# A change to a kernel

A Trainium2 kernel in raw Bass. Each change is traced through the code before it is run; then its result is given, and at the end why.

## The inputs

The reference program's inputs, by name, type and shape:

~~~text
x: float32 [8, 512, 512]
ctx_2048: float32 [8, 64, 512]
mask_BxS2_ik0: int32 [8, 64]
g_xattn: float32 [1]
g_ffn: float32 [1]
L0_xattn_Wq: float32 [512, 512]
L0_xattn_bq: float32 [512]
L0_xattn_Wk: float32 [512, 512]
L0_xattn_bk: float32 [512]
L0_xattn_Wv: float32 [512, 512]
L0_xattn_bv: float32 [512]
L0_xattn_Wo: float32 [512, 512]
L0_xattn_bo: float32 [512]
L0_xattn_ln_gamma: float32 [512]
L0_xattn_ln_beta: float32 [512]
L0_xattn_residual_scale: float32 []
L0_ffn_gate_w: float32 [2048, 512]
L0_ffn_gate_b: float32 [2048]
L0_ffn_val_w: float32 [2048, 512]
L0_ffn_val_b: float32 [2048]
L0_ffn_out_w: float32 [512, 2048]
L0_ffn_out_b: float32 [512]
~~~

## The kernel

This version passes the check below. Parts that the changes do not touch are left out, as marked.

~~~python
import math
from contextlib import ExitStack
import concourse.bass as bass
from concourse import mybir
F32 = mybir.dt.float32
F16 = mybir.dt.float16
BF16 = mybir.dt.bfloat16
I32 = mybir.dt.int32
ALU = mybir.AluOpType
ACT = mybir.ActivationFunctionType
AX = mybir.AxisListType.X
P = 128
# ... lines 13 to 19 left out
HALF = 1536.0
# ... lines 21 to 26 left out
ROUND = 12582912.0 + 0x6600
class Signal:
    def __init__(self, sem, per, first=0):
        self.sem, self.per, self.first = sem, per, first
    def count(self, row, n):
        return (row - self.first) * self.per + n
def build(nc, x, ctx_in, mask, g_x, g_f, Wq, bq, Wk, bk, Wv, bv, Wo, bo, ln_g, ln_b, res_scale,
          gate_w, gate_b, val_w, val_b, out_w, out_b, out):
    B, S, D = x.shape
    T = ctx_in.shape[1]
    F = gate_w.shape[0]
    NH = 16
    HD = D // NH
    KC = D // P
    FC = F // P
    NT = S // P
    CW = 512
    NCH = F // CW
# ... lines 45 to 50 left out
    with es:
        es.enter_context(nc.allow_non_contiguous_dma(reason="small tables"))
        def sb(name, shape, dt=F32):
            return es.enter_context(nc.sbuf_tensor(name, shape, dt))
        def sem(name):
            return es.enter_context(nc.semaphore(name))
        def per_row(name, per, first=0):
            return Signal(sem(name), per, first)
        k_dram = nc.dram_tensor("k_scratch", [P, 2 * KC, B, T], F16, kind="Internal").ap()
        bias_dram = nc.dram_tensor("bias_scratch", [PARTS, 2, F], BF16, kind="Internal").ap()
        v_dram = nc.dram_tensor("v_scratch", [BT, D], F32, kind="Internal").ap()
        ternary = sb("ternary", [P, 3 * KC * F], F16)
# ... lines 63 to 74 left out
        k_cut = area(3).bitcast(F16).rearrange("p (two n) -> p two n", two=2)
# ... lines 76 to 81 left out
        q_parts = room(6).bitcast(F16).rearrange("p (j s) -> p j s", j=NPAIR)
        def high_low(n):
            both = room(n).bitcast(F16).rearrange("p (two k s) -> p two k s", two=2, k=KC)
# ... lines 85 to 87 left out
        cT_both, hT_both = (room(n).bitcast(F16).rearrange("p (k s) -> p k s", k=2 * KC) for n in (7, 8))
# ... lines 89 to 91 left out
        xq32 = room(11)[:, 0:D]
        c_tok = room(11)[:, 2 * D:].rearrange("p (t d) -> p t d", t=2)
        q_whole = c_tok
        hidT = [r.bitcast(F16).rearrange("p (k n) -> p k n", k=FC) for r in (room(2)[:, 0:2 * D], room(3)[:, 2 * D:])]
        hid16 = room(2)[:, 2 * D:].bitcast(F16)
# ... lines 97 to 104 left out
        wq_hi, wq_lo, wo_hi, wo_lo = (sb(n, [P, KC, D], F16) for n in ("wq_hi", "wq_lo", "wo_hi", "wo_lo"))
# ... lines 106 to 109 left out
        unused_abs = valb_b[:, :].bitcast(F16)
        x0 = [xa[:, 0, :], xa[:, 1, :], room(4)[:, 0:D], room(4)[:, D:2 * D]]
        row_max_at = sb("row_max", [1, 5])
        unused_abs_out_w = room(4)[:, 0:2 * D].bitcast(F16)
# ... lines 114 to 126 left out
        kcur = sb("kcur", [P, 2 * NPAIR, 2 * T], F16)
        vcur = sb("vcur", [P, NPAIR, 2 * HD + 2])
        den_inv = sb("den_inv", [P, NT, NH])
        delta = sb("delta", [P, D])
# ... lines 131 to 136 stand in the diff
        ones = sb("ones", [P, P])
        bq_c = sb("bq_c", [P, KC])
# ... lines 139 to 163 left out
        round_c = sb("round_c", [P, 3])
# ... lines 165 to 173 left out
        xscale = sb("xscale", [P, NT])
# ... lines 175 to 180 left out
        psum = es.enter_context(nc.psum_tensor("psum", [P, 8 * CW], F32))
        bank = [psum[:, i * CW:(i + 1) * CW] for i in range(8)]
        psG, psV, psA = bank[0:2], bank[2:4], bank[4:6]
        psT, psO = bank[6], bank[7]
        psPV = psum[:, 4 * CW:6 * CW].rearrange("p (j n) -> p j n", j=NPAIR)
        psPV_first = [psum[:, i * CW:(i + 2) * CW].rearrange("p (j n) -> p j n", j=NPAIR) for i in (0, 2)]
        def half(b):
            return b[:, :].bitcast(F16)
        row_bank, all_max = psT[0:1, P:2 * P], psT[:, 0:5]
        def first_c_bank(t):
            return psA[1] if t % 2 else psT
        def low(ap):
            return ap.bitcast(F16).rearrange("p (n two) -> p n two", two=2)[:, :, 0]
# ... lines 194 to 225 left out
        s_met_sp, s_met_dve, s_met_pool = (sem(f"{e}_waits_met") for e in ("sync", "vector", "pool"))
# ... lines 227 to 273 left out
        xs_ready = per_row("x_scales", NT)
        iv_ready = per_row("inverse_scales", NT)
        iv_part = per_row("inverse_scale_part", NT * PARTS)
# ... lines 277 to 284 stand in the diff
        vb_ready = per_row("val_biased", NT * BIASED_BY_VECTOR)
        hid_ready = per_row("hidden_ready", NT * NCH)
# ... lines 287 to 295 left out
        iT_ready = per_row("inverse_rows_ready", NT)
# ... lines 297 to 303 left out
        def wait(eng, signal, row, n):
            value = signal.count(row, n)
            if isinstance(value, int) and value <= 0:
                return
            eng.wait_ge(signal.sem, value)
        def wait_alone(eng, met, signal, row, n):
            wait(eng, signal, row, n)
            eng.sem_inc(met, 1)
# ... lines 312 to 325 left out
        def ahead(row, t, n):
            return row + (t + n) // NT, (t + n) % NT
# ... lines 328 to 336 left out
        SETUP_BANKS = 4
        IN_TURN = [(name, k) for name in ("wk", "wv", "ctx", "keys", "values", "wq", "wo") for k in range(KC)]
# ... lines 339 to 344 left out
        def _(sp):
# ... lines 346 to 354 left out
            def normed_x(row, t):
                last, u = ahead(row, t, -2)
                wait_alone(sp, s_met_sp, lo_ready, last, u + 1)
                sp.dma_start(xa[:, t % 2, :], x[row, t * P:(t + 1) * P, :]).then_inc(xa_loaded[t % 2].sem, 16)
            def load_keys(row):
                if row is not FIRST + 1:
                    wait_alone(sp, s_met_sp, sc_done, row - 1, NPAIR)
# ... lines 362 to 368 left out
            def residual_x(row, t):
                last, u = ahead(row, t, -2)
                wait_alone(sp, s_met_sp, x1_ready, last, u + 1)
                sp.dma_start(xres[:, t % 2, :], x[row, t * P:(t + 1) * P, :]).then_inc(xt_loaded[t % 2].sem, 16)
            def hidden_T(row, t):
                last, u = ahead(row, t, -2)
                wait_alone(sp, s_met_sp, o_done, last, u + 1)
                for h in range(2):
                    wait_alone(sp, s_met_sp, h16_ready, row, 2 * t + h + 1)
                    sp.dma_start_transpose(hidT[t % 2][:, h * FC // 2:(h + 1) * FC // 2, :],
                                           hid16[:, h * F // 2:(h + 1) * F // 2]).then_inc(hidT_loaded.sem, 16)
            def h_T(row, t):
                if t == 0:
# ... lines 382 to 387 stand in the diff
                wait_alone(sp, s_met_sp, cl_ready, row, t + 1)
                sp.dma_start_transpose(cT_both[:, :, t * P:(t + 1) * P], both16[t % 2]).then_inc(cT_loaded[t % 2].sem, 16)
# ... lines 390 to 396 left out
            def body(b, prev, ffn, att, pre):
                a, c = b + 1, b + 2
                if b is FIRST:
# ... lines 400 to 407 left out
                    normed_x(1, 3)
                    sp.wait_ge(s_wtr, 4)
# ... lines 410 to 415 stand in the diff
                    h_T(1, 3)
                    for t in range(2):
# ... lines 418 to 423 left out
                for t in range(NT):
                    if pre and t == 0 and (prev or not ffn):
                        for u in range(2):
                            normed_x(c, u)
                    if t < 2 and ffn:
                        residual_x(b, t + 2)
                    if t >= 2 and att:
                        residual_x(a, t - 2)
                    if t == 0 and att:
# ... lines 433 to 436 left out
                        wait_alone(sp, s_met_sp, pv_done, a - 1, NT)
# ... lines 438 to 441 left out
                    if prev if t == 0 else ffn:
                        hidden_T(*ahead(b, t, -1))
                    if pre and t in (1, 2):
# ... lines 445 to 455 stand in the diff
                wait_alone(sp, s_met_sp, y_ready, b, t + 1)
# ... lines 457 to 516 left out
        def _(pool):
# ... lines 518 to 524 left out
            G.tensor_copy(eye16[:], eye[:]).then_inc(s_eye, 1)
# ... lines 526 to 544 left out
            def update_start(row, t):
                if row is FIRST + 1 and t == 0:
                    pool.wait_ge(s_tanh, 2)
                wait(pool, xt_loaded[t % 2], row, 16 * (t // 2 + 1))
                G.tensor_tensor(xres[:, t % 2, :], xres[:, t % 2, :], beta_b[:], ALU.add).then_inc(xres_ready.sem, 1)
# ... lines 550 to 556 stand in the diff
                whole, left = inv[:, 0, :], inv[:, 1, :]
                parts = inv_cols[:, t % 2, 0:2 * PARTS * PARTS].rearrange("p (g i j) -> p g i j", g=2, j=PARTS)
# ... lines 559 to 569 left out
            def update_resid(row, t):
# ... lines 571 to 573 left out
                G.tensor_tensor(resid[:, t, :], x1, outb_b[:], ALU.add).then_inc(res_ready.sem, 1)
            def result(row, t):
                wait(pool, ys_ready, row, t + 1)
                G.tensor_tensor(resid[:, t, :], resid[:, t, :], y_part[:, t % 2, :], ALU.add).then_inc(y_ready.sem, 1)
# ... lines 578 to 585 left out
            def body(b, prev, ffn, att, pre):
# ... lines 587 to 602 left out
                if att:
# ... lines 604 to 606 left out
                for t in range(NT):
                    update = att if t == NT - 1 else ffn
                    if update:
                        update_start(*ahead(b, t, 1))
                    if pre:
                        ln1_root(c, t)
                    if prev if t < 2 else ffn:
                        result(*ahead(b, t, -2))
                    attend = att and t == 2
                    if attend:
                        c_low(a, 0)
                    if pre and t == 3:
                        h_low(c, 2)
                    if update:
                        root(*ahead(b, t, 1), 1)
                    if attend:
                        c_low(a, 1)
                    if update:
                        update_inverse(*ahead(b, t, 1))
                    if attend:
                        c_low(a, 2)
                    if update:
                        update_resid(*ahead(b, t, 1))
                    if attend:
                        c_low(a, 3)
                    if pre and t != 2:
# ... lines 633 to 660 left out
        def _(act):
            A = nc.scalar
            def sum_abs(n, c):
# ... lines 664 to 666 left out
                A.activation(unused_abs_out_w if n == 2 else unused_abs, raw_w[n][c], ACT.Abs,
                             accum_out=wsum[:, n, c:c + 1]).then_inc(s_wabs, 1)
            def round_w(n, c):
                act.wait_ge(s_wrec, n + 1)
                A.activation(raw_w[n][c], raw_w[n][c], ACT.Identity, scale=wrec[:, n:n + 1],
                             bias=round_c[:, 0:1]).then_inc(s_wround, 1)
            def weight_copy(n, g):
                act.wait_ge(s_wtr, W_GROUPS * n + g + 1)
                A.activation(weight_T(n, g), half(gate_val_w_bank(n, g)).rearrange("p (k n) -> p k n", k=2), ACT.Identity,
                             bias=round_c[:, 1:2]).then_inc(s_wcopy, 1)
            def norm(row, t):
                wait(act, sh1, row, t + 1)
                tile = x0[t] if row is FIRST + 1 else xa[:, t % 2, :]
                A.activation(tile, tile, ACT.Identity, scale=rstd[:, 0, t:t + 1],
                             bias=shift1[:, t:t + 1]).then_inc(h_ready.sem, 1)
            def first_h_high(t):
                act.wait_ge(s_h0_tr, t + 1)
                A.copy(hT_hi[:, :, t * P:(t + 1) * P],
                       psA[t % 2].rearrange("p (k n) -> p k n", k=KC)).then_inc(s_h0_hi, 1)
            def h_high(row, t):
# ... lines 687 to 695 left out
                A.copy(both16[t % 2][:, 0:D], xa[:, t % 2, :]).then_inc(hi_ready.sem, 1)
            def body(b, prev, ffn, att, pre):
                a, c = b + 1, b + 2
                def silu(t, n):
                    if ffn and not prev and (t, n) == (1, 0):
                        act.wait_ge(s_wtr, 2 * W_GROUPS + 2)
                    wait(act, g_done, b, NCH * t + n + 1)
                    A.activation(gs[:, t % 2, n * CW:(n + 1) * CW], psG[n % 2], ACT.Silu,
                                 scale=dequant[:, t, 0:1]).then_inc(silu_done.sem, 1)
                def quant(row, t):
                    wait(act, hs_ready, row, t + 1)
                    for h in range(2):
# ... lines 708 to 721 stand in the diff
                    older, u = ahead(row, t, -2)
                    wait(act, y_ready, older, u + 1)
                    A.activation(y_part[:, t % 2, :], psO, ACT.Identity,
                                 scale=oscale[:, t:t + 1]).then_inc(ys_ready.sem, 1)
                def hidden_codes(row, t, h):
                    cols = slice(h * F // 2, (h + 1) * F // 2)
                    if h == 0:
                        last, u = ahead(row, t, -1)
                        wait(act, hidT_loaded, last, 16 * 2 * (u + 1))
                    if ffn and not prev and (t, h) == (0, 0):
                        act.wait_ge(s_wtr, 2 * W_GROUPS + 4)
                    wait(act, hq_ready, row, 2 * t + h + 1)
                    A.activation(hid16[:, cols], gs[:, t % 2, cols], ACT.Identity,
                                 bias=round_c[:, 2:3]).then_inc(h16_ready.sem, 1)
                def query(m):
# ... lines 737 to 747 left out
                    A.activation(whole, psA[(m + 1) % 2][:], ACT.Identity, scale=down_q[:, 0:1],
                                 bias=bq_c[:, m:m + 1]).then_inc(qT_ready.sem, 1)
                    wait(act, qT_ready, a, m + 1)
                    A.copy(q_parts[0:P // 2, 2 * m, :], whole[0:P // 2, :])
                    A.copy(q_parts[P // 2:, 2 * m + 1, :], whole[P // 2:, :]).then_inc(qh_ready.sem, 1)
                def exps(js):
                    for j in js:
# ... lines 755 to 757 left out
                        A.activation(probs[:, j, :], psA[(j + 1) % 2][:], ACT.Exp, scale=scur[:, 0:1],
                                     bias=scur[:, 1:2]).then_inc(p_ready.sem, 1)
                def c_high(t):
                    if b is FIRST:
                        act.wait_ge(s_c0_tr, t + 1)
                        A.copy(cT_hi[:, :, t * P:(t + 1) * P],
# ... lines 764 to 767 left out
                    elif pre:
# ... lines 769 to 772 left out
                    A.copy(both16[t % 2][:, 0:D], c_tok[:, t % 2, :]).then_inc(ch_ready.sem, 1)
                def first_row():
# ... lines 775 to 791 left out
                    c_high(2)
                    c_high(3)
# ... lines 794 to 800 stand in the diff
                    h_high(1, 2)
                    h_high(1, 3)
# ... lines 803 to 820 left out
                for t in range(NT):
                    last = ahead(b, t, -1)
                    down = prev if t == 0 else ffn
# ... lines 824 to 839 stand in the diff
                            round_w(2, n - 1)
                        if ffn and not prev and (t, n) == (1, 0):
                            round_w(2, W_CHUNKS - 1)
                        if att and t == 2 and n:
                            c_high(n - 1)
                        if down and n in (CODES_AT, CODES_AT + 1):
                            hidden_codes(*last, n - CODES_AT)
                        if pre and n == 1:
                            norm(c, t)
# ... lines 849 to 860 stand in the diff
                        inverse_rows(*ahead(b, t, 1))
                    if att and t == 2:
                        c_high(NT - 1)
                    if ffn and not prev and t == 0:
                        round_w(2, 2)
                    result_first = attend or not att
                    end = ffn and not att and t == NT - 1
                    if ffn and not result_first:
                        quant(b, t)
                    if down and not end:
                        result(*last)
                    if ffn and result_first and not end:
                        quant(b, t)
            def copy(name, k, dst):
                act.wait_ge(s_pe, TURN[name, k] + 1)
                A.copy(dst[:, k, :], turn_bank(name, k)).then_inc(s_free_act, 1)
            def high(name, n, k, hi):
                act.wait_ge(s_up, n + 1)
                act.wait_ge(s_pe, TURN[name, k] + 1)
                A.activation(hi[:, k, :], turn_bank(name, k), ACT.Identity, scale=up[:, n:n + 1]).then_inc(s_hi, 1)
            def keys(m):
                act.wait_ge(s_pe, TURN["keys", m] + 1)
                A.activation(kv_raw[:, (m // 2 + 1) % 2, m % 2 * D:(m % 2 + 1) * D], turn_bank("keys", m),
                             ACT.Identity, bias=bk_c[:, m:m + 1]).then_inc(s_kraw, 1)
# ... lines 885 to 906 left out
            A.activation(tanh_x[:], gates[:, 0:1], ACT.Tanh)
            A.activation(tanh_f[:], gates[:, 1:2], ACT.Tanh).then_inc(s_tanh, 1)
            def values(r):
                act.wait_ge(s_pe, TURN["values", r] + 1)
                A.copy(v_raw[r // 2][:, r % 2 * D:(r % 2 + 1) * D], turn_bank("values", r)).then_inc(s_free_act, 1)
# ... lines 912 to 917 left out
            A.activation(gamma_b[:], gamma_b[:], ACT.Identity, scale=tanh_x[:, 0:1])
            A.activation(beta_b[:], beta_b[:], ACT.Identity, scale=tanh_x[:, 0:1])
            A.activation(outb_b[:], outb_b[:], ACT.Identity, scale=tanh_f[:, 0:1]).then_inc(s_tanh, 1)
            act.wait_ge(s_up, 4)
            A.activation(k_cut[:, 0, :], kT_all, ACT.Identity, scale=up[:, 3:4]).then_inc(s_khi, 1)
# ... lines 923 to 930 left out
            for q in (2, 3):
                cols = slice(q * QUARTER, (q + 1) * QUARTER)
                A.activation(last_hidden[:, cols], last_hidden[:, cols], ACT.Identity, scale=hscale[:, NT - 1:NT],
                             bias=round_c[:, 0:1]).then_inc(s_end_q[1], 1)
            for q in (2, 3):
                act.wait_ge(s_end_tr[1], q - 1)
                A.activation(hidT[(NT - 1) % 2][:, q * KC:(q + 1) * KC, :].rearrange("p k n -> p (k n)"),
                             half(bank[q])[:, 0:QUARTER], ACT.Identity,
                             bias=round_c[:, 1:2]).then_inc(s_end_T[1], 1)
        @block.vector
        def _(dve):
# ... lines 942 to 952 left out
            def weight_sum(n):
                dve.wait_ge(s_wabs, W_CHUNKS * (n + 1))
                V.tensor_reduce(wsum1[:, n:n + 1], wsum[:, n, :], AX, ALU.add).then_inc(s_wsum, 1)
# ... lines 956 to 969 left out
            def weight_clip(n, c):
                dve.wait_ge(s_wround, sum(g <= (n, c) for g in ROUNDED_BY_SCALAR))
                V.tensor_scalar(raw_w[n][c], raw_w[n][c], ROUND + 1.0, ROUND - 1.0, ALU.min,
                                ALU.max).then_inc(s_wclip, 1)
            def weight_copy(n, g):
# ... lines 975 to 978 left out
                src = half(out_w_bank(g) if n == 2 else gate_val_w_bank(n, g))
# ... lines 980 to 985 left out
                V.tensor_scalar(dst, src, -HALF, None, ALU.add).then_inc(s_wcopy_v, 1)
# ... lines 987 to 996 left out
            def x_stats_var(row, t):
                wait(dve, ag1, row, t + 1)
                V.tensor_scalar(var_e[:, 0, t:t + 1], mv[:, t, 0, 1:2], EPS, None, ALU.add).then_inc(ve1.sem, 1)
# ... lines 1000 to 1019 left out
            def body(b, prev, ffn, att, pre):
                a, c = b + 1, b + 2
                def hidden(t, n):
                    part = gs[:, t % 2, n * CW:(n + 1) * CW]
                    wait(dve, v_done, b, NCH * t + n + 1)
                    if n < BIASED_BY_VECTOR:
                        if not prev and (t, n) == (0, 0):
                            dve.wait_ge(s_vbias, 16)
                        V.scalar_tensor_tensor(out=psV[n % 2], in0=psV[n % 2], scalar=dequant[:, t, 1:2],
                                               in1=valb_b[:, n * CW:(n + 1) * CW],
                                               op0=ALU.mult, op1=ALU.add).then_inc(vb_ready.sem, 1)
                        wait(dve, vb_ready, b, BIASED_BY_VECTOR * t + n + 1)
                        wait(dve, silu_done, b, NCH * t + n + 1)
                        V.tensor_tensor(part, psV[n % 2], part, ALU.mult).then_inc(hid_ready.sem, 1)
                        return
                    wait(dve, silu_done, b, NCH * t + n + 1)
                    V.scalar_tensor_tensor(out=part, in0=psV[n % 2], scalar=dequant[:, t, 1:2], in1=part,
                                           op0=ALU.mult, op1=ALU.mult).then_inc(hid_ready.sem, 1)
                def hidden_max(t, h):
                    wait(dve, hid_ready, b, NCH * t + 2 * h + 2)
                    V.tensor_reduce(hmax[:, t, h:h + 1], gs[:, t % 2, h * F // 2:(h + 1) * F // 2], AX, ALU.max,
                                    apply_absolute_value=True).then_inc(hm_ready.sem, 1)
                def hidden_scale(t):
# ... lines 1043 to 1045 left out
                    wait(dve, hg_ready, b, t + 1)
                    V.reciprocal(hr[:, t:t + 1], hg[:, t:t + 1]).then_inc(hr_ready.sem, 1)
# ... lines 1048 to 1057 stand in the diff
                        wait(dve, wo_done, row, t + 1)
                        V.bn_stats(stats[:, t, 1, :], psA[0]).then_inc(ln_stat.sem, 1)
                    pre_last = pre and update and tx >= 2
                    pre = pre and not pre_last
                    if pre:
                        x_stats_start(c, tx)
                    if update:
                        wait_alone(dve, s_met_dve, ln_stat, row, n)
                        V.bn_aggr(mv[:, t, 1, :], stats[:, t, 1, :]).then_inc(ln_ag.sem, 1)
                    if pre:
                        x_stats_mean(c, tx)
                    if update:
                        wait(dve, ln_ag, row, n)
                        V.tensor_scalar(var_e[:, 1, t:t + 1], mv[:, t, 1, 1:2], rs_down2[:, 0:1], EPS, ALU.mult,
                                        ALU.add).then_inc(ln_ve.sem, 1)
                    if pre:
                        x_stats_var(c, tx)
                    if update:
                        last, u = ahead(row, t, -1)
                        wait(dve, res_ready, last, u + 1)
# ... lines 1078 to 1081 left out
                def new_x(row, t):
# ... lines 1083 to 1085 left out
                    V.scalar_tensor_tensor(out=x1, in0=delta[:], scalar=rstd[:, 1, t:t + 1], in1=xres[:, t % 2, :],
                                           op0=ALU.mult, op1=ALU.add).then_inc(x1_ready.sem, 1)
                def x1_stats(row, t):
# ... lines 1089 to 1094 left out
                    V.tensor_scalar(var_e[:, 2, t:t + 1], mv[:, t, 2, 1:2], EPS, None, ALU.add).then_inc(ln_ve.sem, 1)
                def input_scale(row, t):
                    last, u = ahead(row, t, -1)
                    wait(dve, xq_ready, last, u + 1)
                    V.tensor_scalar(x1c, x1, mv[:, t, 2, 0:1], None, ALU.subtract).then_inc(xc_ready.sem, 1)
                    wait(dve, xc_ready, row, t + 1)
                    V.tensor_reduce(xmax[:, t:t + 1], x1c, AX, ALU.max,
# ... lines 1102 to 1108 left out
                    if b is not FIRST:
                        V.tensor_scalar(dequant[:, t, :], deq[:, 0:2], xg[:, t:t + 1], None, ALU.mult)
# ... lines 1111 to 1116 stand in the diff
                    V.tensor_scalar(both, both, EXP_HI, EXP_LO, ALU.min, ALU.max).then_inc(p_clip.sem, 1)
                def attention_out(t):
# ... lines 1119 to 1122 left out
                    last, u = ahead(a, t, -2)
# ... lines 1124 to 1127 left out
                    else:
                        wait(dve, cl_ready, last, u + 1)
# ... lines 1130 to 1139 left out
                def first_row():
# ... lines 1141 to 1162 left out
                    new_x(0, 0)
                    x1_stats(0, 0)
# ... lines 1165 to 1170 stand in the diff
                    V.tensor_scalar(dequant[:, 0, :], deq[:, 0:2], xg[:, 0:1], None, ALU.mult).then_inc(s_const, 1)
                    x_stats(1, 3)
                    weight_copy(0, 1)
                    weight_copy(0, 3)
# ... lines 1175 to 1181 stand in the diff
                    weight_copy(0, 7)
                    weight_clip(1, 1)
# ... lines 1184 to 1189 left out
                out_w_now = ffn and not prev
                for t in range(NT):
                    nxt, last = ahead(b, t, 1), ahead(b, t, -1)
                    update = att if t == NT - 1 else ffn
                    down = prev if t == 0 else ffn
                    if ffn and t == NT - 1:
# ... lines 1196 to 1198 left out
                    else:
                        statistics(update, pre, *nxt, t)
                    for n in range(NCH):
# ... lines 1202 to 1204 left out
                        if ffn and (t < NT - 1 or n):
# ... lines 1206 to 1208 left out
                        if att and t == 2:
# ... lines 1210 to 1221 left out
                        if n == (1 if ffn and t == NT - 1 else 0):
                            if update:
                                new_x(*nxt)
                            if pre:
# ... lines 1226 to 1229 left out
                        if n == 1:
                            if update:
# ... lines 1232 to 1248 stand in the diff
                        hidden_scale(t)
# ... lines 1250 to 1257 stand in the diff
                        q_low(a, KC - 1)
                    if att and t == 1:
# ... lines 1260 to 1281 left out
            def clean(y, src, one):
                V.tensor_scalar(y, src, FMAX, LIM, ALU.is_gt, ALU.mult)
                then(V.tensor_scalar(one, src, -FMAX, -LIM, ALU.is_lt, ALU.mult))
                then(V.tensor_tensor(y, y, one, ALU.add))
# ... lines 1286 to 1370 left out
            for q in (0, 1):
                cols = slice(q * QUARTER, (q + 1) * QUARTER)
                V.tensor_scalar(last_hidden[:, cols], last_hidden[:, cols], hscale[:, NT - 1:NT], ROUND, ALU.mult,
                                ALU.add).then_inc(s_end_q[0], 1)
            for q in (0, 1):
                dve.wait_ge(s_end_tr[0], q + 1)
                V.tensor_scalar(hidT[(NT - 1) % 2][:, q * KC:(q + 1) * KC, :].rearrange("p k n -> p (k n)"),
                                half(bank[q])[:, 0:QUARTER], -HALF, None, ALU.add).then_inc(s_end_T[0], 1)
            for i, (t, cols) in enumerate(END_PIECES):
# ... lines 1380 to 1384 left out
                V.scalar_tensor_tensor(out=resid[:, t, cols], in0=(psO if t == NT - 2 else psA[0])[:, cols],
                                       scalar=oscale[:, t:t + 1], in1=resid[:, t, cols], op0=ALU.mult,
                                       op1=ALU.add).then_inc(s_end_y, 1)
        @block.tensor
        def _(pe):
            M = nc.tensor
            def weight_total(n):
                pe.wait_ge(s_wsum, n + 1)
                M.matmul(psO[:, n:n + 1], ones[:], wsum1[:, n:n + 1], start=True, stop=True).then_inc(s_wtot, 1)
            def largest_in_a_row(n):
# ... lines 1395 to 1397 left out
                M.transpose(row_bank, amax1[:, n:n + 1], eye[:]).then_inc(s_amaxT, 1)
            def largest_to_all(n):
                pe.wait_ge(s_rmax, n + 1)
                M.matmul(all_max[:, n:n + 1], ones[0:1, :], row_max_at[:, n:n + 1], start=True,
                         stop=True).then_inc(s_amax, 1)
            def weight_transpose(n, g):
# ... lines 1404 to 1416 left out
                for i in range(8):
                    if n < 2:
                        k, r = 2 * (g % 2) + i // KC, i % KC
                        src = low(raw_w[n][g // 2])[:, r * D + k * P:r * D + (k + 1) * P]
                    else:
                        k, r = 8 * (g % 2) + i, g // 2
                        src = low(raw_w[n][r])[:, k * P:(k + 1) * P]
                    ins = M.transpose(half(ps)[:, i * P:(i + 1) * P], src, eye16[:])
                ins.then_inc(s_wtr, 1)
            def first_h_transpose(t):
# ... lines 1427 to 1429 left out
                for k in range(KC):
                    ins = M.transpose(psA[t % 2][:, k * P:(k + 1) * P], x0[t][:, k * P:(k + 1) * P], eye[:])
                ins.then_inc(s_h0_tr, 1)
            bo = bo_parts[:]
            def body(b, prev, ffn, att, pre):
                a, c = b + 1, b + 2
                def gate_val(t, i):
# ... lines 1437 to 1444 stand in the diff
                        for h in range(2):
                            pe.wait_ge(*copied(0, 2 * i + h))
# ... lines 1447 to 1471 stand in the diff
                        wait(pe, ys_ready, last, u + 1)
                        wait(pe, hidT_loaded, row, 16 * 2 * (t + 1))
                    for k in chunks:
                        ins = M.matmul(psO[:], hidT[t % 2][:, k, :], wo2[:, k, :], start=(k == 0), stop=(k == FC - 1))
                    if FC - 1 in chunks:
                        ins.then_inc(o_done.sem, 1)
                def products(ps, pairs):
                    for n, (lhsT, rhs) in enumerate(pairs):
                        if b is FIRST and rhs is bo:
                            pe.wait_ge(s_bo, 16 * PARTS)
                        ins = M.matmul(ps[:], lhsT, rhs, start=(n == 0), stop=(n == len(pairs) - 1))
                    return ins
                def query(m):
# ... lines 1485 to 1487 left out
                    elif m == 0:
                        if ffn and not prev:
# ... lines 1490 to 1500 left out
                def scores(j):
# ... lines 1502 to 1509 left out
                    M.matmul(psA[(j + 1) % 2][:], kcur[:, j, :], q_parts[:, j, :], start=True, stop=False)
                    M.matmul(psA[(j + 1) % 2][:], kcur[:, NPAIR + j, :], q_parts[:, j, :],
                             start=False, stop=True).then_inc(sc_done.sem, 1)
                def weighted(t):
# ... lines 1514 to 1524 left out
                    for j in range(NPAIR):
                        for e in range(2):
                            half_rows = slice(e * T, (e + 1) * T)
                            ins = M.matmul(sums[half_rows, j, 0:2 * HD + 2],
# ... lines 1529 to 1531 left out
                def first_c_transpose(t):
# ... lines 1533 to 1535 left out
                    for k in range(KC):
                        ins = M.transpose(first_c_bank(t)[:, k * P:(k + 1) * P], c_tok[:, t % 2, k * P:(k + 1) * P],
# ... lines 1538 to 1548 left out
                def first_row():
# ... lines 1550 to 1567 left out
                    for g in range(SETUP_BANKS):
                        weight_transpose(0, g)
# ... lines 1570 to 1576 stand in the diff
                        weight_transpose(1, g)
                if b is FIRST:
                    first_row()
                    return
                out_w_now = ffn and not prev
                for t in range(NT):
                    nxt, last = ahead(b, t, 1), ahead(b, t, -1)
                    update = att if t == NT - 1 else ffn
                    finish = prev if t == 0 else ffn
                    attend = att and t == 2
                    if ffn and t == NT - 1:
                        gate_val(t, 0)
                    if update:
                        if t == 1 and att:
# ... lines 1591 to 1593 left out
                        if not (t == 2 and att) and not (out_w_now and t == 0):
                            project(*nxt)
                    for i in range(NCH):
                        if ffn and (t < NT - 1 or i):
# ... lines 1598 to 1602 left out
                        if att and t == 0:
                            query(i)
                        if out_w_now and t == 0 and i == NCH - 1:
# ... lines 1606 to 1613 left out
                    if att and t == 1:
                        if out_w_now:
                            pe.wait_ge(*copied(2, W_GROUPS - 1))
                        for j in range(NPAIR):
                            scores(j)
                            if finish and j in BETWEEN_SCORES:
                                down(*last, BETWEEN_SCORES[j])
                    before = AFTER_SCORES if att and t == 1 else FC if t == NT - 1 else FC // 2
# ... lines 1622 to 1628 stand in the diff
                        down(*last, range(before, FC))
                    if att and t == 1 and ffn:
                        wait(pe, p_ready, a, NPAIR)
                        project(*ahead(b, t, 2))
            pe.wait_ge(s_eye, 3)
            n_pe = [0]
            def product(what, write):
                n = n_pe[0]
                assert IN_TURN[n] == what
                if n >= SETUP_BANKS:
                    used = IN_TURN[n - SETUP_BANKS]
                    if used in BY_SCALAR:
                        pe.wait_ge(s_free_act, BY_SCALAR[used] + 1)
                    elif used in BY_VECTOR:
                        pe.wait_ge(s_free_dve, BY_VECTOR[used] + 1)
                    else:
                        pe.wait_ge(s_kraw, used[1] + 1)
                write(bank[n % SETUP_BANKS]).then_inc(s_pe, 1)
                n_pe[0] += 1
            def transposed(src, k):
                def write(ps):
                    for r in range(KC):
                        ins = M.transpose(ps[:, r * P:(r + 1) * P], blocks(src)[:, r, k * P:(k + 1) * P], eye[:])
# ... lines 1652 to 1657 left out
            def projected(lhsT, rhs):
                def write(ps):
                    for k in range(KC):
                        ins = M.matmul(ps[:], lhsT(k), rhs(k), start=(k == 0), stop=(k == KC - 1))
# ... lines 1662 to 1665 left out
            def values(r):
                if r == 0:
                    pe.wait_ge(s_qkb, 16 * 3)
                def write(ps):
                    for k in range(KC):
                        M.matmul(ps[:], ctxT_all[:, k, r * P:(r + 1) * P], wvT[:, k, :], start=(k == 0), stop=False)
                    return M.matmul(ps[:], ones[0:1, :], delta[0:1, :], start=False, stop=True)
# ... lines 1673 to 1701 left out
            last_hidden = low(gs[:, (NT - 1) % 2, :])
            for q in (0, 2, 1, 3):
                pe.wait_ge(s_end_q[q // 2], q % 2 + 1)
                for k in range(KC):
                    at = q * QUARTER + k * P
                    ins = M.transpose(half(bank[q])[:, k * P:(k + 1) * P], last_hidden[:, at:at + P], eye16[:])
                ins.then_inc(s_end_tr[q // 2], 1)
            for q in (0, 2, 1, 3):
                pe.wait_ge(s_end_T[q // 2], q % 2 + 1)
                for k in range(q * KC, (q + 1) * KC):
                    ins = M.matmul(psA[0][:], hidT[(NT - 1) % 2][:, k, :], wo2[:, k, :], start=(k == 0),
# ... lines 1713 to 1717 left out
CODES_AT = 0
FIRST = -1
# ... lines 1720 to 1725 stand in the diff
_INS = ['x', 'ctx_2048', 'mask_BxS2_ik0', 'g_xattn', 'g_ffn', 'L0_xattn_Wq', 'L0_xattn_bq', 'L0_xattn_Wk',
        'L0_xattn_bk', 'L0_xattn_Wv', 'L0_xattn_bv', 'L0_xattn_Wo', 'L0_xattn_bo', 'L0_xattn_ln_gamma',
# ... lines 1728 to 1743 left out
~~~

## The check

Each version is built for the chip and then run in the instruction-level simulator with its race detector on. The run must end, and the outputs must be finite and agree with the reference within bounds. A version can fail by a data race, a semaphore race, a deadlock, NaN or inf, wrong values, a read of memory that it has not written, or a refusal by the build. The simulator fills memory that was never written with NaN and refuses most reads of bytes that still belong to an earlier tile. The race detector takes semaphore waits and drains, with what follows from them, as order. Queue order serves between TensorE's matmuls and transposes, except in the row-tile case below; on another engine it does not order a compute instruction's write after an earlier compute instruction's read, whatever the distance. It also counts as data races, when nothing orders them, two engines on one PSUM bank and 32-partition quadrant, reads included; two matmuls from different row tiles of one tiling mode into one bank and quadrant; and two Pool instructions in which different Q7 cores both read or both write the same 16 partitions, the cores being counted from each operand's start partition. A wait on an engine's compute instruction covers its earlier compute instructions. Most reads of SBUF or PSUM bytes last written under another tensor's name are refused, padding included.

## Change 1, to the kernel above

~~~diff
--- before.py
+++ after.py
@@ -131,6 +131,7 @@
         x1_both = sb("x1_both", [P, 2 * D])
         x1, x1c = delta[:], x1_both[:, D:]
         both16 = [r.bitcast(F16) for r in (room(11)[:, D:2 * D], x1_both[:, 0:D])]
+        xq16 = sb("xq16", [P, D], F16)
         xqT = sb("xqT", [P, 2, KC, P], F16)
         eye = sb("eye", [P, P])
         eye16 = sb("eye16", [P, P], F16)
@@ -277,8 +278,9 @@
         iv_left = per_row("inverse_scale_left", NT * (PARTS - 1))
         xq_ready = per_row("x_rounded", NT)
         res_ready = per_row("resid_ready", NT)
-        xq_tr = per_row("xq_transposed", NT)
-        xqT_ready = per_row("xqT_ready", NT)
+        xc16_ready = per_row("x_codes_ready", NT)
+        iv_tr = per_row("inverse_transposed", NT)
+        xqT_loaded = per_row("xqT_loaded", 16 * NT)
         g_done = per_row("gate_product", NT * NCH)
         v_done = per_row("val_product", NT * NCH)
         silu_done = per_row("silu_done", NT * NCH)
@@ -382,6 +384,11 @@
                     wait_alone(sp, s_met_sp, q_done, row - 1, KC)
                 wait_alone(sp, s_met_sp, lo_ready, row, t + 1)
                 sp.dma_start_transpose(hT_both[:, :, t * P:(t + 1) * P], both16[t % 2]).then_inc(hT_loaded[t % 2].sem, 16)
+            def x_T(row, t):
+                last, u = ahead(row, t, -2)
+                wait_alone(sp, s_met_sp, v_done, last, NCH * (u + 1))
+                wait_alone(sp, s_met_sp, xc16_ready, row, t + 1)
+                sp.dma_start_transpose(xqT[:, t % 2, :, :], xq16[:, :]).then_inc(xqT_loaded.sem, 16)
             def c_T(row, t):
                 if t == 0:
                     wait_alone(sp, s_met_sp, wo_done, row - 1, NT)
@@ -410,6 +417,7 @@
                     load_w(2, 0)
                     sp.wait_ge(s_wabs, 2 * W_CHUNKS)
                     sp.dma_start(valb_b[:, :], bcast(val_b[0:F // 2], F // 2)).then_inc(s_vbias, 16)
+                    x_T(0, 0)
                     sp.wait_ge(s_wtr, 6)
                     load_w(2, 1)
                     h_T(1, 2)
@@ -445,11 +453,17 @@
                         normed_x(c, t + 1)
                     if prev if t < 2 else ffn:
                         store(*ahead(b, t, -2))
+                    update = att if t == NT - 1 else ffn
+                    if update and not (att and t == 2) and not (pre and t == 3):
+                        x_T(*ahead(b, t, 1))
                     if att and t == 2:
                         for u in range(NT):
+                            if u == C_T_AHEAD and update:
+                                x_T(*ahead(b, t, 1))
                             c_T(a, u)
                     if pre and t == 3:
                         h_T(c, 2)
+                        x_T(*ahead(b, t, 1))
                     if pre and t != 2:
                         h_T(c, t)
             def store(b, t):
@@ -550,7 +564,7 @@
                 root(row, t, 0)
             def update_inverse(row, t):
                 last, u = ahead(row, t, -2)
-                wait_alone(pool, s_met_pool, xq_tr, last, u + 1)
+                wait_alone(pool, s_met_pool, iv_tr, last, u + 1)
                 wait_alone(pool, s_met_pool, xr_ready, row, t + 1)
                 if row is FIRST + 1 and t == 0:
                     pool.wait_ge(s_const, 3)
@@ -708,14 +722,8 @@
                         cols = slice(h * F // 2, (h + 1) * F // 2)
                         A.activation(gs[:, t % 2, cols], gs[:, t % 2, cols], ACT.Identity,
                                      scale=hscale[:, t:t + 1], bias=round_c[:, 0:1]).then_inc(hq_ready.sem, 1)
-                def round_input(row, t):
-                    last, u = ahead(row, t, -1)
-                    wait(act, xq_tr, last, u + 1)
-                    wait(act, xs_ready, row, t + 1)
-                    A.activation(xq32, x1c, ACT.Identity, scale=xscale[:, t:t + 1],
-                                 bias=round_c[:, 0:1]).then_inc(xq_ready.sem, 1)
                 def inverse_rows(row, t):
-                    wait(act, xqT_ready, row, t + 1)
+                    wait(act, iv_tr, row, t + 1)
                     A.copy(inv_rows[:, t % 2, :], psT[:, 2 * P:3 * P]).then_inc(iT_ready.sem, 1)
                 def result(row, t):
                     wait(act, o_done, row, t + 1)
@@ -794,7 +802,6 @@
                     weight_copy(0, 0)
                     weight_copy(0, 2)
                     sum_abs(1, 3)
-                    round_input(0, 0)
                     round_w(0, 2)
                     norm(1, 2)
                     norm(1, 3)
@@ -824,16 +831,12 @@
                     attend = att and t == 2
                     update = att if t == NT - 1 else ffn
                     for n in range(NCH):
-                        if n == NCH - 1 and t == 0 and update:
-                            round_input(*ahead(b, t, 1))
                         if ffn:
                             silu(t, n)
                         if ffn and not prev and (t, n) == (0, 0):
                             sum_abs(2, W_CHUNKS - 1)
                         if pre and (t, n) == (3, 0):
                             h_high(c, 2)
-                        if n == NCH - 1 and t > 1 and update:
-                            round_input(*ahead(b, t, 1))
                         if att and t == 0:
                             query(n)
                         if ffn and not prev and t == 0 and n in (1, 2):
@@ -849,12 +852,8 @@
                     if att and t == 1:
                         wait(act, mask_set, a, 1)
                         exps(range(2))
-                        if update:
-                            round_input(*ahead(b, t, 1))
                         exps(range(2, NPAIR - 2))
                         exps(range(NPAIR - 2, NPAIR))
-                    if update and t == 1 and not att:
-                        round_input(*ahead(b, t, 1))
                     if pre and t != 2:
                         h_high(c, t)
                     if update:
@@ -1048,10 +1047,6 @@
                     V.tensor_scalar(oscale[:, t:t + 1], hg[:, t:t + 1], deq[:, 2:3], None, ALU.mult)
                     wait(dve, hr_ready, b, t + 1)
                     V.tensor_scalar(hscale[:, t:t + 1], hr[:, t:t + 1], QMAX, None, ALU.mult).then_inc(hs_ready.sem, 1)
-                def xq_T(row, t):
-                    wait(dve, xq_tr, row, t + 1)
-                    V.tensor_scalar(xqT[:, t % 2, :, :].rearrange("p k n -> p (k n)"), half(psT)[:, 0:D], -HALF, None,
-                                    ALU.add).then_inc(xqT_ready.sem, 1)
                 def statistics(update, pre, row, t, tx):
                     n = 2 * t + 1
                     if update:
@@ -1111,6 +1106,14 @@
                     wait(dve, xr_ready, row, t + 1)
                     V.tensor_scalar(xscale[:, t:t + 1], xr[:, t:t + 1], rstd[:, 2, t:t + 1], QMAX, ALU.mult,
                                     ALU.mult).then_inc(xs_ready.sem, 1)
+                def input_codes(row, t):
+                    last, u = ahead(row, t, -1)
+                    wait(dve, xc16_ready, last, u + 1)
+                    wait(dve, xs_ready, row, t + 1)
+                    V.tensor_scalar(xq32, x1c, xscale[:, t:t + 1], ROUND, ALU.mult, ALU.add).then_inc(xq_ready.sem, 1)
+                    wait(dve, xqT_loaded, last, 16 * (u + 1))
+                    wait(dve, xq_ready, row, t + 1)
+                    V.tensor_scalar(xq16[:, :], xq32, -ROUND, None, ALU.add).then_inc(xc16_ready.sem, 1)
                 def bound(i):
                     wait(dve, p_ready, a, 2 * i + 2)
                     both = probs[:, 2 * i:2 * i + 2, :]
@@ -1165,6 +1168,7 @@
                     first_c_low(2)
                     first_c_low(3)
                     input_scale(0, 0)
+                    input_codes(0, 0)
                     weight_sum(1)
                     x_stats(1, 2)
                     weight_scale(1)
@@ -1175,7 +1179,6 @@
                     x_shift(1, 2)
                     x_shift(1, 3)
                     weight_clip(0, 2)
-                    xq_T(0, 0)
                     weight_round(0, 3)
                     weight_clip(1, 0)
                     weight_copy(0, 5)
@@ -1232,17 +1235,15 @@
                                 x1_stats(*nxt)
                             if update and not (att and t == 2):
                                 input_scale(*nxt)
+                                input_codes(*nxt)
                             if ffn and not (out_w_now and t == 1):
                                 hidden_max(t, 0)
                         if n == 2 and update and att and t == 2:
                             input_scale(*nxt)
+                            input_codes(*nxt)
                         if n == 3:
-                            if update and not att:
-                                xq_T(*nxt)
                             if ffn:
                                 hidden_max(t, 1)
-                            if update and att and t >= 2:
-                                xq_T(*nxt)
                         if att and t == 0 and n:
                             q_low(a, n - 1)
                     if ffn:
@@ -1250,8 +1251,6 @@
                     if att and t == 1:
                         for i in range(NPAIR // 4):
                             bound(i)
-                    if update and att and t < 2:
-                        xq_T(*nxt)
                     if out_w_now and t == 0:
                         weight_copy(2, 1)
                     if att and t == 0:
@@ -1437,8 +1436,7 @@
                     m = NCH * t + i + 1
                     cols = slice(i * CW, (i + 1) * CW)
                     if i == 0:
-                        wait(pe, xqT_ready, b, t + 1)
-                        wait(pe, iT_ready, b, t + 1)
+                        wait(pe, xqT_loaded, b, 16 * (t + 1))
                         if t == 0 and not prev:
                             pe.wait_ge(s_brow, 16 * 2 * PARTS)
                     if t == 0 and not prev:
@@ -1447,25 +1445,24 @@
                         pe.wait_ge(*copied(1, max(2 * i + 1, i + 2)))
                     for g, ps, w, done, used in ((0, psG[i % 2], wg, g_done, silu_done),
                                                  (1, psV[i % 2], wv, v_done, hid_ready)):
-                        if m > 2:
-                            wait(pe, used, b, m - 2)
+                        wait(pe, used, *(b, m - 2) if m > 2 else (b - 1, NT * NCH + m - 2))
                         for k in range(KC):
                             biased = g == 0 or i >= BIASED_BY_VECTOR
                             ins = M.matmul(ps[:], xqT[:, t % 2, k, :], w[:, k, cols], start=(k == 0),
                                            stop=(k == KC - 1 and not biased))
                         if biased:
+                            if i == 0:
+                                wait(pe, iT_ready, b, t + 1)
                             at = (g * F // 2) + i * CW
                             ins = M.matmul(ps[:], inv_rows[:, t % 2, :], bias_parts[:, at:at + CW],
                                            start=False, stop=True)
                         ins.then_inc(done.sem, 1)
-                def xq_transpose(row, t):
-                    wait(pe, xq_ready, row, t + 1)
-                    codes = low(xq32)
-                    for k in range(KC):
-                        M.transpose(half(psT)[:, k * P:(k + 1) * P], codes[:, k * P:(k + 1) * P], eye16[:])
+                def inverse_transpose(row, t):
+                    last, u = ahead(row, t, -1)
+                    wait(pe, iT_ready, last, u + 1)
                     wait(pe, iv_part, row, PARTS * (t + 1))
                     M.matmul(psT[:, 2 * P:3 * P], inv_cols[:, t % 2, :], eye_b16[:],
-                             start=True, stop=True).then_inc(xq_tr.sem, 1)
+                             start=True, stop=True).then_inc(iv_tr.sem, 1)
                 def down(row, t, chunks):
                     if 0 in chunks:
                         last, u = ahead(row, t, -1)
@@ -1570,7 +1567,7 @@
                     wait(pe, d_ready, 0, 1)
                     project(0, 1)
                     weight_total(1)
-                    xq_transpose(0, 0)
+                    inverse_transpose(0, 0)
                     for g in range(SETUP_BANKS, W_GROUPS):
                         weight_transpose(0, g)
                     for g in range(W_GROUPS):
@@ -1622,7 +1619,7 @@
                     if finish and not (att and t == 1):
                         down(*last, range(before))
                     if update:
-                        xq_transpose(*nxt)
+                        inverse_transpose(*nxt)
                     if out_w_now and t == 0:
                         weight_transpose(2, 1)
                     if finish and before < FC:
@@ -1720,6 +1717,7 @@
 W_CHUNKS = 4
 W_GROUPS = 8
 BIASED_BY_VECTOR = 2
+C_T_AHEAD = 2
 BETWEEN_SCORES = {1: range(0, 5), 2: range(5, 6), 3: range(6, 9), 4: range(9, 10), 5: range(10, 11), 6: range(11, 12)}
 AFTER_SCORES = 12
 OUT_W_EARLY = 2
~~~

### Trace

1. Hunks in order:
- New `xq16`, [P, D] F16. With D = NH*HD and `psum` slices of 512, it is 1024 bytes per partition.
- `xq_tr` and `xqT_ready` go; `xc16_ready`, `iv_tr` and `xqT_loaded` (16 per tile) come.
- SP gains `x_T`: DMA transpose `xq16` -> `xqT[:, t % 2]`. It is called in the first row, once per tile in the loop, inside the `c_T` loop at u == 2, and between `h_T(c,2)` and `h_T(c,3)`.
- Pool `update_inverse` waits `iv_tr`.
- ACT loses `round_input`; `inverse_rows` waits `iv_tr`.
- DVE loses `xq_T` and gains `input_codes` (`xq32`, then `xq16`).
- PE `gate_val` waits `xqT_loaded`; `iT_ready` moves into the biased branch; `used` waits now cover m = 1, 2.
- PE `inverse_transpose` writes only `psT[:, 2P:3P]`.
- `C_T_AHEAD = 2`.

2. Values. Before, ACT added ROUND and `low(xq32)` gave f16 words 0x6600 + code, from which 1536 was removed. Now DVE computes x1c*scale + ROUND. ROUND = 12609024, below 2^24 and above 2^23, so the spacing is 1. `-ROUND` then leaves the exact integer code, which f16 holds. Separate rounding of the product can move only near-ties. The numeric change is negligible.

3. Shape of the DMA. `xqT[:, t % 2, :, :]` is [P, KC, P] and the source is [P, KC*P], the same form as `hT_both[:, :, ...]` from `both16`. Element (p, k, s) becomes code (s, k*128+p), which is what PE transposes gave. The dtype is 2-byte, there are 128 partitions, the destination is SBUF and the queue is SP. The Trainium skill's DMA page says two transposing streams corrupt each other; every transpose printed is on SP, one stream.

4. Could `xq16` be overwritten while its DMA reads it? `wait(dve, xqT_loaded, last, 16 * (u + 1))` precedes the second op. Tile (0,0): last = (-1,3), count -64+64 = 0, skipped, no earlier DMA. Tile (0,1): 16. Row 1 tile 0: last (0,3), 64. DMA t needs `xc16_ready` t, which needs all 16 increments of DMA t-1. Thus one DMA is in flight, and the shared semaphore's waits cannot be met by a mixture of transfers.

5. `xqT` slot reuse. DMA t waits `v_done, last, NCH * (u + 1)` with last = t-2. For (0,2) that is NCH, the final val matmul of tile 0; TensorE matmuls complete in order, so the gate reads are covered too. For (1,0) it is row 0, 3*NCH. For (0,0) and (0,1) the counts are at or below 0 and the slot is unused.

6. `xq32` and `x1c` on DVE. Is queue order relied upon? First op: waits `xc16_ready` of the previous tile (the earlier read) and `xs_ready` of this one. Second op: waits `xq_ready` of this one. The next `input_scale` still waits `xq_ready` last before writing `x1c`. Each hazard has a wait.

7. `psT` and `inv_rows`. PE waits `iT_ready` of the previous tile, then `iv_part`; ACT waits `iv_tr`. (0,0) skips the first wait: 0. Could the first `psT` write collide with ACT or DVE reading context tiles 0 and 2 there? `first_c_low(2)` and `(3)` stand before `input_scale(0, 0)` on DVE, and `iv_part` comes after Pool's `xr_ready` wait, so the DVE reads are covered. The ACT read is covered if the low part waits for its high part, which it must subtract; that line is left out. `inv_rows[t % 2]` is rewritten after `iv_tr` t, issued on PE after `gate_val` t-2. `inv_cols` is rewritten after `iv_tr` t-2.

8. Is `iT_ready` still ahead of every `inv_rows` read? At i = 0, g = 0 gives `biased` true, so the wait stands directly before the bias matmul. Val at i = 0 is unbiased (0 < 2). Later reads follow in PE order.

9. Removed chains. `xqT_ready` formerly protected psG/psV at the start of a row. The new form: m = 1 counts to b*NT*NCH - 1, m = 2 to b*NT*NCH. For b = 0 these are -1 and 0, skipped; there the `copied` waits hold, as printed. For b = 1 they require the last two uses of row 0. Each bank pair is covered.

10. `dequant[:, t]` read by `silu`: ACT no longer waits `xs_ready`. Does `g_done` imply the write? PE waited `xqT_loaded`, SP waited `xc16_ready`, and DVE wrote `dequant` before it. For (0,0) the write follows `input_codes(0, 0)`, so this chain misses it. The other one, `iT_ready` <- `iv_tr` <- `iv_part` <- Pool's `s_const` 3, includes that DVE increment provided it is among the three; the write ends in `.then_inc(s_const, 1)`. `g_done` follows the `iT_ready` wait.

11. ACT's own reuse of `gs`: `silu(t)` overwrites what `hidden_codes(t-2)` read. PE's `down(t-2)` waited `hidT_loaded`, behind `h16_ready`, and stands before `gate_val(t)`. The removed waits were not needed. PE's lost wait on ACT's `xq_ready` is partly replaced by `iv_part` (DVE via `xr_ready`) and `iT_ready`. The reuse of psA after queries at t = 1 rests on lines 1591-1593, left out.

12. Deadlock, first row. SP stops at `x_T(0, 0)` before `load_w(2, 1)`. DVE's `input_codes(0, 0)` needs only `xs_ready`, from `input_scale`. The `s_wabs` wait of 8 in front needs ACT `sum_abs(1, 3)`, which follows copies fed by PE groups 0 and 2. Nothing printed there needs the later SP loads.

13. Deadlock, t = 0, 1. SP: `hidden_T(last)`, then `x_T(nxt)`, then `h_T(c,t)`. `input_codes` runs at n == 1 and needs xres and normed x, issued in earlier SP positions.

14. t = 2 with att. SP: `c_T(a,0)`, `c_T(a,1)`, `x_T(b,3)`, `c_T(a,2)`, `c_T(a,3)`. DVE gives the codes at n == 2. Could those need `c_T(a,2)`? `c_high(2)` reuses `both16[0]`, freed by `c_T(a,0)`. Pool runs c_low(0), root, c_low(1), then `update_inverse`, which needs DVE's `xr_ready`; only then c_low(2). The SP order fits: c_T(a,0) and c_T(a,1) need nothing after `input_scale`.

15. t = 3 with pre: `h_T(c,2)` needs `h_low(c,2)`, which Pool runs before `root(...,1)`; then x_T(a,0); then h_T(c,3). With pre false, the general branch issues it once. With att false, update is false and none is due. Each tile has one DMA.

16. Space and names: +1 KiB per partition, total not formable from the printed lines; one more semaphore net. `xq16` is wholly written by DVE before the first DMA. Tensor_scalar operands are SBUF with a [P,1] fp32 scalar, legal. Bytes of `room(11)[:, 0:D]` from set-up were already overwritten under this name; the set-up readers are not printed.

17. Weighing: no printed line shows a fault. The riskiest new access is DVE's write of `xq16` against the preceding transpose, closed by `wait(dve, xqT_loaded, last, 16 * (u + 1))`; next is the SP order at t = 2, closed by `C_T_AHEAD = 2`. What remains is unseen space and hidden chains. The forecast is a pass.

Verdict before the run: it passes the check (chance of passing: 77 in 100).

### Result

The version passed the check. It also gave the right result on a Trainium2 chip.

## Why change 1 passed

A near version failed with a data race:

~~~text
PsumBankConflict: PSUM bank conflict (core 0): PE WRITE(psum) and the earlier Activation READ(psum) both use PSUM bank 0, partitions 0-31, and nothing orders them: the earlier instruction is Activation instruction #171 and engine PE is only synchronized with Activation instructions through #169.
Prior Instruction I-1743 : ACT Activation wait:S[gate_product]>=15 out=[dt.float32@arena_set+3072:[[24576, 128], [1, 512]]] in=[dt.float32@psum_set:[[4096, 128], [1, 512]], 0, dt.float32@dequant_set+6:[[8, 128], [1, 1]], 0] func=ActivationFunctionType.Silu  update:S[silu_done]++1
[cut]
~~~

From that version to this one:

~~~diff
--- before.py
+++ after.py
@@ -1446,6 +1446,5 @@
                     for g, ps, w, done, used in ((0, psG[i % 2], wg, g_done, silu_done),
                                                  (1, psV[i % 2], wv, v_done, hid_ready)):
-                        if m > 2:
-                            wait(pe, used, b, m - 2)
+                        wait(pe, used, *(b, m - 2) if m > 2 else (b - 1, NT * NCH + m - 2))
                         for k in range(KC):
                             biased = g == 0 or i >= BIASED_BY_VECTOR
~~~

The change could most easily have broken at a row's first writes to the gate and value banks. The new `wait(pe, used, *(b, m - 2) if m > 2 else (b - 1, NT * NCH + m - 2))` keeps that right.

The message names PE's write of bank 0 against the Silu that waited `gate_product>=15`: row 0, t = 3, n = 2, bank `psG[0]`. The next gate product there is row 1, tile 0, i = 0 (m = 1), which the near version's `if m > 2` leaves without a wait on `silu_done`. The new line makes PE wait `silu_done` 15, and for m = 2, 16; the value banks get `hid_ready` 15 and 16.

Before the change, `wait(pe, iT_ready, b, t + 1)` stood ahead of the first gate matmul, and ACT runs `inverse_rows` after the tile's Silus. `xqT_ready` came from DVE's `xq_T` at n == 3. Now `iT_ready` is waited only before the bias matmul, after KC writes to the bank. `xqT_loaded` follows `input_codes` at n == 1, too early for n = 2.

The deciding rule is the check's: two engines on one PSUM bank and quadrant need order, reads included. The PSUM page also calls such an overlap a hardware error on trn2. The near version on a chip: not run.

The trace in hindsight. Step 9 decided it: it found the removed protection and counted the replacement waits correctly (-1 and 0 for row 0, skipped; 15 and 16 for row 1). It named only `xqT_ready` as the former guard; the moved `iT_ready`, taken up in step 8 only for `inv_rows`, guarded the gate banks too. Step 17 ranked `xq16` and the SP order as riskiest and did not name this place. Steps 7, 11 and 16 left points on unprinted lines: ACT's context read of `psT`, the reuse of `psA`, and space with the set-up readers. The simulator pass settles these for the check; the chip run shows a right result, not the order of every pair.

To carry over. When a wait is moved later or its producer is issued earlier, list every bank reuse it covered indirectly, especially a row's first uses that skip their own wait, and count the wait that now covers each.
